# A change to a kernel

A Trainium2 kernel in raw Bass. Each change is traced through the code before it is run; then its result is given, and at the end why.

## The inputs

From the reference program:

~~~python
kernel_name = 'mk_conv_preact_d1_conv_nchw128_r4_7ad01b'
~~~

The reference program's inputs, by name, type and shape:

~~~text
x: float32 [32, 32, 110, 110]
L0_conv_conv_w: float32 [1, 32, 7, 7]
L0_conv_conv_b: float32 [1]
L0_conv_bn_g: float32 [1]
L0_conv_bn_b: float32 [1]
L0_conv_bn_m: float32 [1]
L0_conv_bn_v: float32 [1]
L0_conv_w_qkv: float32 [96, 32]
L0_conv_b_qkv: float32 [96]
L0_conv_w_o: float32 [32, 32]
L0_conv_b_o: float32 [32]
L0_conv_ln1_g: float32 [32]
L0_conv_ln1_b: float32 [32]
L0_conv_w1: float32 [64, 32]
L0_conv_b1: float32 [64]
L0_conv_w2: float32 [32, 64]
L0_conv_b2: float32 [32]
L0_conv_ln2_g: float32 [32]
L0_conv_ln2_b: float32 [32]
~~~

## The kernel

This version passes the check below. Parts that the changes do not touch are left out, as marked.

~~~python
import concourse.bass as bass
from concourse import mybir
from contextlib import ExitStack
def preact_conv_token_attention(
    nc, x, conv_w, conv_b, bn_g, bn_b, bn_m, bn_v, w_qkvT, b_qkv, w_oT, b_o, ln1_g, ln1_b,
    w1T, b1, w2T, b2, ln2_g, ln2_b, pos, const, out,
):
    f32, bf16, fp16, u32 = mybir.dt.float32, mybir.dt.bfloat16, mybir.dt.float16, mybir.dt.uint32
    ALU, ACT, AX = mybir.AluOpType, mybir.ActivationFunctionType, mybir.AxisListType.X
    B, C, H, _ = x.shape
    HW = H * H
    NB = 128 // C
    G = B // NB
    NH, HD = 8, C // 8
    K, HALF = 192, 96
    KS, DIL = 7, 5
    U = 30
    RQ, BLKS, BW = 30, 6, 5 * H
    XI, RT, RING = 4, 7, 40
    IW = RQ * H
    OUT_T, CUT = 11, (3 * H, 2 * H)
    FCH, FL = 32, 379
    PADDED = FCH * FL
    CW, CBLK = 5 * (H + 15), 7 * (55 * (H + 15) + 5)
    BASE, TALL = (0, 8, 15, 23), (8, 7, 8, 7)
    EPS = 1e-5
    TOPK_STEPS = 25
    table = [nc.dram_tensor(f"table{n}", [112 * NB * RQ * 4, C], f32).ap() for n in range(G)]
# ... lines 29 to 34 stand in the diff
        def sb(name, shape, dt=f32):
            return ctx.enter_context(nc.sbuf_tensor(name, shape, dt))
# ... lines 37 to 39 left out
        def raised(name, per=1, step=1):
            s = ctx.enter_context(nc.semaphore(name))
            counted[s.name] = per, step
            return s
        def upto(s, g, k=None):
            per, step = counted[s.name]
            return step * (per * g + (per if k is None else k + 1))
        NCONST = const.shape[1]
        cst = sb("cst", [128, NCONST])
        at = [0]
        def take(p, n):
            v = cst[0:p, at[0]:at[0] + n]
            at[0] += n
            return v
        ident = take(128, 128)
# ... lines 55 to 61 stand in the diff
        first_chunk = take(128, NB)
        tab_base = take(HALF, 8)
        imp_base = take(HALF, 8)
# ... lines 65 to 70 stand in the diff
        wq = sb("wq", [128, 128])
        wk = sb("wk", [128, 128])
        wv = sb("wv", [128, 128])
        wo = sb("wo", [128, 128])
        w1 = sb("w1", [128, 2, 128])
        w2 = sb("w2", [128, 64])
        qk_bias = sb("qk_bias", [128, 2])
# ... lines 78 to 81 left out
        X = sb("X", [128, XI, IW])
        xt = sb("xt", [112, 4, 512])
# ... lines 84 to 88 left out
        mom = sb("mom", [128, G * NB, 6])
        cvr = sb("cvr", [KS * OUT_T, 2, CW])
        y7 = sb("y7", [H, NB, KS, H])
# ... lines 92 to 116 left out
        tok_pos = sb("tok_pos", [HALF, 8, C])
        tok_imp = sb("tok_imp", [HALF, 8])
# ... lines 119 to 133 stand in the diff
        sq = sb("sq", [HALF, 8, C])
        ra = sb("ra", [HALF, 8, C])
        rb = sb("rb", [HALF, 8, C])
        rs = sb("rs", [HALF, 4, 8])
# ... lines 138 to 141 left out
        sc = pb("sc", [128, 2, 512])
        pp = pb("pp", [128, 512])
        ms = pb("ms", [128, 512])
# ... lines 145 to 185 left out
        tokt_ok = raised("tokt_ok")
        tokt_cp = raised("tokt_cp")
# ... lines 188 to 199 stand in the diff
        o_ok = raised("o_ok", 8)
        oa_tr = raised("oa_tr")
# ... lines 202 to 223 left out
        out_w = [raised(f"out_w{i}", 1, 64) for i in range(4)]
        own = {e: ctx.enter_context(nc.semaphore(f"own_{e}")) for e in ("dve", "act", "pool")}
# ... lines 226 to 235 stand in the diff
        def back_bank(g, u):
            return xb if g >= TWO_BANKS and u % 2 else tr
        def at(slot, first, n=1):
            g, k = (slot - first) // U, (slot - first) % U
            return [(g, k)] if k < n and 0 <= g < G else []
# ... lines 241 to 256 stand in the diff
            for r in range(4):
                slot = BASE[b] + 2 * r
                if 2 * r + 1 < TALL[b]:
                    rounds[slot].append((4 * b + r, 0, 2))
# ... lines 261 to 286 left out
        def _(sp):
# ... lines 288 to 312 left out
            sp.dma_start(parts_dram[:, :, :, H:120, :].rearrange("g q b i j -> (g q b) (i j)"),
                         y7[0:G * 3 * NB].rearrange("p b k j -> p (b k j)").bitcast(bf16)[:, 0:10 * H]).then_inc(pad_w, 16)
            sp.dma_start(conv_rows[:, KS * OUT_T * CW:CBLK], zrow[0:2 * NB, 0:CBLK - KS * OUT_T * CW]).then_inc(pad_w, 16)
            for n in range(2):
                sp.dma_start(imp_flat[n].rearrange("(b x) o -> b (x o)", b=NB)[:, HW:PADDED],
                             zrow[0:NB, 0:PADDED - HW]).then_inc(pad_w, 16)
            def table_out(g, u):
                n = U * g + u
                sp.wait_ge(xt_cp, upto(xt_cp, g, u))
                sp.dma_start(table_jn[g][:, 512 * u:512 * u + 512], xt[:, n % 4, :]).then_inc(tab_w[n % 4], 16)
# ... lines 323 to 377 left out
            def imp_load(g):
# ... lines 379 to 384 stand in the diff
                             parts[:].rearrange("p q b j -> p (q b) j")).then_inc(parts_w, 16)
            for s in SLOTS:
# ... lines 387 to 411 left out
                for g, n in at(s, FLAT):
# ... lines 413 to 418 stand in the diff
                sp.wait_ge(out_w[n], upto(out_w[n], 3 * G - 1))
        NL = loads[0]
        @block.tensor
        def _(pe):
            mm = nc.tensor.matmul
            def unit_in(g, u):
# ... lines 425 to 435 left out
                bank = tr if g == 0 and u % 2 else xb
# ... lines 437 to 440 left out
            def conv_part(g, r, first, last_z):
# ... lines 442 to 448 left out
                for z in range(first, last_z):
                    blk_in = 2 * q + z
                    pe.wait_ge(xn_ok, upto(xn_ok, g, 3 * b + blk_in // 2))
                    at0 = BW * blk_in + CUT[0] * half
# ... lines 453 to 457 left out
            sc_read, pp_read, ms_read = ([], []), [], []
            def count(g, k):
                for value in backed[-1:]:
                    pe.wait_ge(res_ok, value)
                pe.wait_ge(cnt_ok, upto(cnt_ok, g, k))
                mm(tr[:, COUNT + k:COUNT + k + 1], blk[:], cnt[:], start=True, stop=True).then_inc(cnt_sum, 1)
                searched.append(upto(small_rd, g, k))
            def unit_back(g, u):
                n = U * g + u
                bank = back_bank(g, u)
                if bank is tr:
                    for value in backed[-1:]:
                        pe.wait_ge(res_ok, value)
                    for value in searched[-1:]:
                        pe.wait_ge(small_rd, value)
                    backed.append(upto(res_ok, g, u))
                else:
                    pe.wait_ge(xt_cp, upto(xt_cp, G - 1))
                    for value in backed_xb[-1:]:
                        pe.wait_ge(res_ok, value)
# ... lines 478 to 482 left out
            def spread(g, u):
# ... lines 484 to 490 left out
                at0 = 4 * H * u % (2 * IW)
                mm(ib[:, 0:4 * H], bones[:], imp_b[:, at0:at0 + 4 * H], start=True, stop=True).then_inc(ib_ok, 1)
            def thresholds(g):
                for value in backed[-1:]:
                    pe.wait_ge(res_ok, value)
                searched.append(upto(small_rd, g, TOPK_STEPS))
                pe.wait_ge(tsel_ok, upto(tsel_ok, g))
                mm(tr[0:H, THR:THR + NB], ones[:, 0:H], tsel[:], start=True, stop=True).then_inc(tb_ok, 1)
            def offsets(g):
                for value in backed[-1:]:
                    pe.wait_ge(res_ok, value)
# ... lines 502 to 504 left out
                mm(tr[0:H, TOTS:TOTS + 8], ones[0:H, 0:H], tot[:], start=True, stop=True).then_inc(off_ok, 1)
            def pick(g):
                pe.wait_ge(hot_ok, upto(hot_ok, g))
                for p in range(2):
                    for sem, value in sc_read[p][-1:]:
                        pe.wait_ge(sem, value)
# ... lines 511 to 516 left out
            def moments_spread(g):
                pe.wait_ge(diag_ok, upto(diag_ok, g))
                for sem, value in pp_read[-1:]:
                    pe.wait_ge(sem, value)
                pp_read.append((tok_ok, upto(tok_ok, g)))
                mm(pp[0:HALF, 0:256], ones[0:C, 0:HALF], diag[:], start=True, stop=True).then_inc(rep_ok, 1)
# ... lines 523 to 529 left out
            def project(g):
                pe.wait_ge(tokt_cp, upto(tokt_cp, g))
                for p in range(2):
# ... lines 533 to 590 stand in the diff
                for sem, value in ms_read[-1:]:
                    pe.wait_ge(sem, value)
                for half in range(2):
                    last = nc.tensor.transpose(ms[:, 256 + HALF * half:256 + HALF * half + HALF],
# ... lines 595 to 603 left out
            def feed(g):
                pe.wait_ge(t1_ok, upto(t1_ok, g))
                for sem, value in ms_read[-1:]:
                    pe.wait_ge(sem, value)
# ... lines 608 to 611 left out
            def feed_in(g):
                pe.wait_ge(t1_cp, upto(t1_cp, g))
                for sem, value in sc_read[1][-1:]:
                    pe.wait_ge(sem, value)
# ... lines 616 to 628 left out
            for s in SLOTS:
                if s == 0:
                    pe.wait_ge(dve_set, upto(dve_set, 0, 1))
                if s == EMBED:
                    pe.wait_ge(ready, 16 * NL)
# ... lines 634 to 654 stand in the diff
                    offsets(g)
                for g, n in at(s, MIX + 1):
                    mix_out(g)
                for g, n in at(s, MIX + 3):
# ... lines 659 to 663 left out
                for g, n in at(s, EMBED + 1):
                    moments_spread(g)
                for g, n in at(s, EMBED + 2):
# ... lines 667 to 675 stand in the diff
                    for part in rounds[n][1:2]:
                        conv_part(g, part[0], part[1], part[2])
                for g, n in at(s, SCORES, U):
                    if n in value_at:
# ... lines 680 to 685 left out
        def _(act):
            mine = [0]
            A = nc.scalar.activation
            def link(ins):
                mine[0] += 1
                ins.then_inc(own["act"], 1)
                act.wait_ge(own["act"], mine[0])
            def unit_in(g, u):
# ... lines 694 to 699 left out
                bank = tr if g == 0 and u % 2 else xb
                nc.scalar.copy(xt[0:H, n % 4, :], bank[0:H, :]).then_inc(xt_cp, 1)
            def round_copy(g, r):
# ... lines 703 to 706 left out
                rows = cvr[:, q, :].rearrange("p (r j) -> p r j", j=H + 15)[:, 3 * half:5 if half else 3, 15:H + 15]
                nc.scalar.copy(rows, cv[0:KS * OUT_T, 0:CUT[half]].rearrange("p (r j) -> p r j", j=H)).then_inc(cv_cp, 1)
            def importance(g):
                act.wait_ge(y_ok, upto(y_ok, g))
                link(A(ge[:].rearrange("p b j -> p (b j)"), yy[:].rearrange("p b j -> p (b j)"), ACT.Gelu,
                       scale=bn[:, 5:6], bias=bn[:, 6:7]))
                A(ge[:], ge[:], ACT.Exp, scale=-1.0).then_inc(gelu_ok, 1)
            def unit_back(g, u):
# ... lines 715 to 718 left out
                for b, at0, w in spans(u):
                    last = A(wgt[:, n % 2, at0:at0 + w], ib[:, at0:at0 + w], ACT.Identity, scale=mom[:, NB * g + b, 2:3],
                             bias=eps_col[:, 1:2])
                last.then_inc(wgt_ok, 1)
            def embed(g):
                act.wait_ge(tokt_ok, upto(tokt_ok, g))
                nc.scalar.copy(tok_t[:], pp[:, 0:K]).then_inc(tokt_cp, 1)
# ... lines 726 to 762 stand in the diff
            def feed(g):
                act.wait_ge(t1_tr, upto(t1_tr, g))
                nc.scalar.copy(act_t[:], ms[:, 256:256 + K]).then_inc(t1_cp, 1)
            def feed_in(g):
                act.wait_ge(h_ok, upto(h_ok, g))
                A(hid[:].rearrange("p a q -> p (a q)"), sc[:, 1, 0:2 * K], ACT.Relu, bias=b1_col[:]).then_inc(h_cp, 1)
# ... lines 769 to 771 left out
            for s in SLOTS:
                if s == 24:
                    act.wait_ge(ready, 16 * NL)
                    link(nc.scalar.mul(qk_bias[:, 0:1], qk_bias[:, 0:1], -HD ** -0.5))
# ... lines 776 to 794 stand in the diff
                for g, n in at(s, 0, U):
# ... lines 796 to 810 left out
        def _(pool):
            gp = nc.gpsimd
            mine = [0]
            def link(ins):
                mine[0] += 1
                ins.then_inc(own["pool"], 1)
                pool.wait_ge(own["pool"], mine[0])
            def normalise(g, b, part):
                m = NB * g + b
                if part == 0:
                    pool.wait_ge(var_ok, upto(var_ok, g, b))
                    gp.tensor_tensor(mom[:, m, 2:3], mom[:, m, 4:5], eps_col[:, 0:1], ALU.pow).then_inc(rstd_ok, 1)
# ... lines 823 to 826 left out
                gp.tensor_scalar(v, v, mom[:, m, 3:4], mom[:, m, 2:3], ALU.add, ALU.mult).then_inc(xn_ok, 1)
            def split(g, n):
# ... lines 829 to 835 left out
                else:
                    gp.tensor_copy(parts[:, 2], im[:]).then_inc(part_ok, 1)
            def gather(g, n):
# ... lines 839 to 847 left out
                k, kind = n // 3, n % 3
# ... lines 849 to 863 stand in the diff
                for b, at0, w in spans(u):
                    v = res[:, first + at0:first + at0 + w]
                    last = gp.tensor_scalar(v, v, 1.0, mom[:, NB * g + b, 0:1], ALU.mult, ALU.add)
# ... lines 867 to 873 left out
            for s in SLOTS:
                if s == 27:
# ... lines 876 to 883 stand in the diff
                    pool.wait_ge(v1_ok, upto(v1_ok, g))
                    gp.tensor_tensor(rs[:, 2, :], rs[:, 1, :], power_in, ALU.pow).then_inc(r1_ok, 1)
# ... lines 886 to 894 stand in the diff
                for g, n in at(s, SCATTER, 4):
# ... lines 896 to 903 left out
        def _(dve):
            v = nc.vector
            mine = [0]
            def post(ins):
                mine[0] += 1
                ins.then_inc(own["dve"], 1)
            def sync():
                dve.wait_ge(own["dve"], mine[0])
            def link(ins):
                post(ins)
                sync()
# ... lines 915 to 921 left out
            def moments(m):
# ... lines 923 to 934 left out
                v.tensor_copy(mom[3 * C:4 * C, m, :], mom[0:C, m, :]).then_inc(var_ok, 1)
# ... lines 936 to 940 left out
            def refine(g, k):
                dve.wait_ge(cnt_sum, upto(cnt_sum, g, k))
                step = 2.0 ** -(k + 1)
                v.tensor_scalar(th[:, 1:2], tr[:, COUNT + k:COUNT + k + 1], K - 0.5, step, ALU.is_ge, ALU.mult).then_inc(small_rd, 1)
# ... lines 945 to 952 left out
            def find_first(g):
                v.tensor_scalar(tsel[:], first_chunk, th[:, 3:4], None, ALU.mult).then_inc(tsel_ok, 1)
# ... lines 955 to 971 left out
            def find_ranks(g):
                dve.wait_ge(off_ok, upto(off_ok, g))
                post(v.tensor_copy(off[:, 0:8], tr[0:H, OFFS:OFFS + 8]))
                v.tensor_scalar(off[:, 8:12], tr[0:H, TOTS:TOTS + 4], -1.0, float(K), ALU.mult, ALU.add).then_inc(small_rd, 1)
# ... lines 976 to 985 left out
            def find_hot(g):
# ... lines 987 to 993 left out
                v.scalar_tensor_tensor(hot[:, NB - 1], iota_k, startend[:, 2 * NB - 1:2 * NB], hot_a[:, NB - 1],
                                       op0=ALU.is_lt, op1=ALU.mult).then_inc(hot_ok, 1)
            def find_rest(g):
# ... lines 997 to 999 left out
                v.scalar_tensor_tensor(im[:].rearrange("p b j -> p (b j)"), gt[:].rearrange("p b j -> p (b j)"), 0.5,
                                       imp[:].rearrange("p b j -> p (b j)"), op0=ALU.is_lt, op1=ALU.mult).then_inc(im_ok, 1)
            def find_index(g, half):
# ... lines 1003 to 1010 left out
                for half in range(2):
                    ks = slice(NB * half, NB * half + NB)
                    rows = sc[0:HALF, half, 0:448].rearrange("p (b j) -> p b j", j=112)[:, :, 110]
# ... lines 1014 to 1023 left out
            def importance_sum(g, b):
                dve.wait_ge(y7_in[b], upto(y7_in[b], g))
                v.reduce_sum(yy[:, b], y7[:, b].rearrange("p k j -> p j k"), AX).then_inc(y_ok, 1)
            def importance(g, n):
# ... lines 1028 to 1031 left out
                v.reciprocal(ge[:, b], yy[:, b]).then_inc(imp_ok, 1)
# ... lines 1033 to 1040 left out
            def embed(g):
# ... lines 1042 to 1046 left out
                for half in range(2):
                    ks = slice(NB * half, NB * half + NB)
                    post(v.tensor_tensor(tok[:, ks], tok_x[:, g % 2, ks], m, ALU.subtract))
                sync()
                for half in range(2):
                    ks = slice(NB * half, NB * half + NB)
                    post(v.tensor_tensor(tok[:, ks], tok[:, ks], r, ALU.mult))
                sync()
                link(v.tensor_tensor(tok[:], tok[:], tok_imp[:].unsqueeze(2).to_broadcast([HALF, 8, C]), ALU.mult))
                v.tensor_tensor(tok[:], tok[:], tok_pos[:], ALU.add).then_inc(tok_ok, 1)
            def value_rows(g):
# ... lines 1058 to 1084 stand in the diff
                    post(v.tensor_tensor(out_v[:, halves[half]], y[:, halves[half]], rep[:, bias], ALU.add))
                sync()
                link(v.tensor_tensor(out_v[:], out_v[:], res_in[:], ALU.add))
# ... lines 1088 to 1100 left out
            def unit_back(g, u):
# ... lines 1102 to 1108 left out
                for b, at0, w in spans(u):
                    last = v.scalar_tensor_tensor(res[:, first + at0:first + at0 + w], back_bank(g, u)[:, at0:at0 + w],
                                                  mom[:, NB * g + b, 0:1], wgt[:, n % 2, at0:at0 + w],
                                                  op0=ALU.subtract, op1=ALU.mult)
# ... lines 1113 to 1119 stand in the diff
            sync()
            v.memset(X[64:128, :, 5 * BW:IW], 0.0).then_inc(x_pad, 1)
            v.memset(vpad[:, :, :, HD:HD + 1], 1.0).then_inc(dve_set, 1)
# ... lines 1123 to 1127 left out
            for z in range(8):
                for s in range(4):
                    low = 4 * (z // 4 * 2 + z % 4) + s - OUT_T * (z // 4) - 3
                    t0, t1 = max(0, low), min(OUT_T - 1, low + KS - 1)
                    if t0 <= t1 and 4 * (z // 4 * 2 + z % 4) + s < 2 * OUT_T:
                        q = slice(C * s, C * s + C)
                        post(v.tensor_copy(w_conv[q, z, :, t0:t1 + 1], w_small[q, :, t0 - low:t1 - low + 1]))
            post(v.tensor_copy(blk[:], blk_f))
# ... lines 1136 to 1141 stand in the diff
                    dve.wait_ge(ready, 16 * NL)
                    link(v.tensor_scalar(bn[:, 7:8], bn[:, 4:5], EPS, None, ALU.add))
                    v.tensor_tensor(bn[:, 6:7], bn[:, 0:1], bn[:, 3:4], ALU.subtract).then_inc(dve_set, 1)
                if s == 29:
# ... lines 1146 to 1148 left out
                    link(v.tensor_scalar(bn[:, 6:7], bn[:, 6:7], bn[:, 5:6], bn[:, 2:3], ALU.mult, ALU.add))
                for g, n in at(s, SEARCH, TOPK_STEPS):
                    count(g, n)
# ... lines 1152 to 1159 stand in the diff
                    if g or b:
                        for k in ((0, 1), (2,), (3,), (4,), (5,), (6, 7))[n]:
# ... lines 1162 to 1207 left out
def constants(H, C, NB, NH, K):
    import numpy as np
    def wide(a):
        a = np.asarray(a, np.float32)
        return np.concatenate([a, np.zeros((128 - a.shape[0], a.shape[1]), np.float32)])
    p = np.arange(128)
    rows = np.arange(H)
# ... lines 1215 to 1221 stand in the diff
        np.arange(12)[:, None] % NB == p[None, :] // C,
    )], axis=1).astype(np.float32)
# ... lines 1224 to 1231 left out
def kernel(**inputs):
# ... lines 1233 to 1237 left out
    B, C, H, _ = a["x"].shape
# ... lines 1239 to 1254 left out
~~~

## The check

Each version is built for the chip and then run in the instruction-level simulator with its race detector on. The run must end, and the outputs must be finite and agree with the reference within bounds. A version can fail by a data race, a semaphore race, a deadlock, NaN or inf, wrong values, a read of memory that it has not written, or a refusal by the build. The simulator fills memory that was never written with NaN and refuses most reads of bytes that still belong to an earlier tile.

## Change 1, to the kernel above

~~~diff
--- before.py
+++ after.py
@@ -29,6 +29,7 @@
     table_jn = [t.rearrange("(j x) c -> j (x c)", j=112) for t in table]
     conv_rows = nc.dram_tensor("conv_rows", [NB * 2, CBLK], f32).ap()
     imp_flat = [nc.dram_tensor(f"imp_flat{n}", [NB * PADDED, 1], f32).ap() for n in range(2)]
+    qk_rows = [nc.dram_tensor(f"qk_rows{n}", [6, 2, 4, 16 * K], bf16).ap() for n in range(G)]
     parts_dram = nc.dram_tensor("parts_dram", [G, 3, NB, 120, H], bf16).ap()
     ctx = ExitStack()
     with ctx:
@@ -55,7 +56,7 @@
         ones = take(128, 128)
         tri = take(H, H)
         blk_f = take(128, 128)
-        head_mask = take(128, NB * NH)
+        head_pick = take(100, 4)
         iota_k = take(H, K)
         slot_col = take(HALF, 2)
         row_cols = take(H, 2)
@@ -65,6 +66,8 @@
         bones_f = take(12, 128)
         blk = sb("blk", [128, 128], fp16)
         bones = sb("bones", [12, 128], bf16)
+        ident_b = sb("ident_b", [HALF, HALF], bf16)
+        sel = sb("sel", [100, 4, HALF], bf16)
         zrow = sb("zrow", [H, H])
         w_conv = sb("w_conv", [128, 8, KS, OUT_T])
         w_small = sb("w_small", [128, KS, KS])
@@ -119,15 +122,16 @@
         diag = sb("diag", [C, 256])
         tok2 = [sb(f"tok{n}", [HALF, 8, C]) for n in range(2)]
         tok_t = sb("tok_t", [128, K])
-        q_t = sb("q_t", [128, K])
-        k_t = sb("k_t", [128, K])
+        qk_f = sb("qk_f", [128, 2, K])
+        qk_p = sb("qk_p", [128, 2, 3, K], bf16)
+        QK = sb("QK", [128, 2, 4 * NB, K], bf16)
         vpad = sb("vpad", [HALF, 2, NB * NH, 8])
-        qm = sb("qm", [128, NH, K])
-        pr = sb("pr", [HALF, 2, NH, K])
-        least = sb("least", [HALF, 2, 2])
-        pt = sb("pt", [HALF, 2, 2, NH, HALF])
-        o_t = sb("o_t", [128, 2, HALF])
-        rden = sb("rden", [HALF, 2, 4])
+        least = sb("least", [HALF, 2, 4, 4])
+        least_p = sb("least_p", [HALF, 4, 64], bf16)
+        least_t = sb("least_t", [100, 2, K], bf16)
+        pt = sb("pt", [HALF, 2, 2, NH // 2, K])
+        o_t = sb("o_t", [128, K])
+        rden = sb("rden", [HALF, NH])
         o_tok = sb("o_tok", [HALF, 2, NB, C])
         act_t = sb("act_t", [128, K])
         hid = sb("hid", [128, 2, K])
@@ -188,12 +192,16 @@
         qkv_ok = raised("qkv_ok")
         qk_cp = raised("qk_cp", 2)
         v_cp = raised("v_cp")
-        qm_ok = raised("qm_ok", 4 * NB)
+        split_ok = raised("split_ok")
+        rows_w = raised("rows_w", 1, 6 * 16)
+        rows_in = raised("rows_in", 1, 18 * 16)
         s_ok = raised("s_ok", 32)
         least_ok = raised("least_ok", 32)
+        lp_ok = raised("lp_ok", NB)
+        lt_tr = raised("lt_tr", NB)
+        lt_cp = raised("lt_cp", NB)
+        st_ok = raised("st_ok", 32)
         e_ok = raised("e_ok", 32)
-        pt_tr = raised("pt_tr", 32)
-        pt_cp = raised("pt_cp", 32)
         pv_ok = raised("pv_ok", 8)
         ot_cp = raised("ot_cp", 8)
         ot_tr = raised("ot_tr", 8)
@@ -226,10 +234,10 @@
         block = ctx.enter_context(nc.Block())
         LOAD, INTO, MOMENTS, NORMAL = -21, -11, -5, (-3, -2, -1)
         TAPS, SUM, GELU, IMP_OUT, FLAT = (10, 17, 25, 31), (13, 20, 28, 33), 34, 36, 38
-        SEARCH, IMP_IN, MASKS, RANKS, PICK, INDEX = 40, 58, 65, 66, 68, 69
-        GATHER, REST, SPLIT, PARTS_OUT = 70, 74, (80, 84, 86), 90
-        EMBED, SCORES = 84, 88
-        MIX, SCATTER, BACK = SCORES + 27, SCORES + 34, SCORES + 40
+        SEARCH, IMP_IN, MASKS, RANKS, PICK, INDEX = 40, 58, 65, 66, 68, 68
+        GATHER, REST, SPLIT, PARTS_OUT = 69, 74, (80, 84, 86), 90
+        EMBED, SCORES = 82, 90
+        MIX, SCATTER, BACK = SCORES + 26, SCORES + 33, SCORES + 38
         IMPB = (BACK - 3, BACK + 1, BACK + 9, BACK + 16)
         SLOTS = range(INTO, U * G + BACK + 1)
         TWO_BANKS = next(g for g in range(G + 1) if U * g + BACK > U * (G - 1) + INTO + U - 1)
@@ -241,16 +249,14 @@
         def images(slot, first, n=1):
             return [(g, b, slot - first - U * g - BASE[b]) for g in range(G) for b in range(NB)
                     if 0 <= slot - first - U * g - BASE[b] < n]
-        score_at, turn_at, value_at, mask_at = {}, {}, {}, {}
-        for v, at0 in enumerate((0, 5, 12, 17)):
-            for d, ks in enumerate(((0, 1), (2,), (3, 4), (5,), (6, 7))):
-                score_at[at0 + d] = [8 * v + k for k in ks]
-            for d, ks in enumerate(((0, 1), (2,), (3,), (4, 5), (6, 7))):
-                turn_at[at0 + 3 + d] = [8 * v + k for k in ks]
+        score_at, turned_at, value_at, least_at, column_at = {}, {}, {}, {}, {}
+        for b in range(NB):
             for d in range(4):
-                value_at[at0 + 6 + d] = (2 * v + d // 2, d % 2)
-                if v:
-                    mask_at[at0 - 2 + d] = 4 * v + d
+                score_at[5 * b + d] = 8 * b + 2 * d, 8 * b + 2 * d + 1
+                turned_at[5 * b + 5 + d] = 8 * b + 2 * d, 8 * b + 2 * d + 1
+                value_at[5 * b + 7 + d] = 2 * b + d // 2, d % 2
+            least_at[5 * b + 3] = b
+            column_at[5 * b + 4] = b
         rounds = [[] for _ in range(U)]
         round_end = {}
         for b in range(NB):
@@ -379,6 +385,21 @@
                 if g:
                     sp.wait_ge(im_ok, upto(im_ok, g - 1))
                 sp.dma_start(imp[:], imp_rows[g % 2]).then_inc(imp_in, 16)
+            def rows_out(g):
+                sp.wait_ge(split_ok, upto(split_ok, g))
+                for n in range(6):
+                    sp.dma_start(qk_rows[g][n].rearrange("a d (x c) -> x (a d) c", c=K), qk_p[:, n // 3, n % 3, :]
+                                 ).then_inc(rows_w, 16)
+            def rows_back(g):
+                sp.wait_ge(rows_w, upto(rows_w, g))
+                if g:
+                    sp.wait_ge(s_ok, upto(s_ok, g - 1))
+                    sp.wait_ge(st_ok, upto(st_ok, g - 1))
+                for t in range(9):
+                    i, j = t // 3, 3 + t % 3
+                    for odd in range(2):
+                        sp.dma_start(QK[64 * odd + 4 * t:64 * odd + 4 * t + 4].rearrange("p n x c -> p n (x c)"),
+                                     qk_rows[g][i:j + 1:j - i, odd].rearrange("n d x -> d n x")).then_inc(rows_in, 16)
             def parts_out(g):
                 sp.wait_ge(part_ok, upto(part_ok, g))
                 sp.dma_start(parts_dram[g, :, :, 0:H, :].rearrange("q b i j -> i (q b) j"),
@@ -413,6 +434,10 @@
                     flat_load(g)
                 for g, n in at(s, IMP_IN):
                     imp_load(g)
+                for g, n in at(s, EMBED + 5):
+                    rows_out(g)
+                for g, n in at(s, EMBED + 7):
+                    rows_back(g)
                 for g, n in at(s, PARTS_OUT):
                     parts_out(g)
             for n in range(4):
@@ -533,58 +558,69 @@
                     for sem, value in sc_read[p][-1:]:
                         pe.wait_ge(sem, value)
                     sc_read[p].append((qk_cp, upto(qk_cp, g, p)))
-                for sem, value in ms_read[-1:]:
-                    pe.wait_ge(sem, value)
-                ms_read.append((v_cp, upto(v_cp, g)))
+                pp_read.append((v_cp, upto(v_cp, g)))
                 mm(sc[:, 0, 0:K], wq[:], tok_t[:], start=True, stop=True)
                 mm(sc[:, 1, 0:K], wk[:], tok_t[:], start=True, stop=True)
                 for half in range(2):
-                    last = mm(ms[0:HALF, 128 * half:128 * half + 128], tok_t[:, HALF * half:HALF * half + HALF], wv[:],
+                    last = mm(pp[0:HALF, 128 * half:128 * half + 128], tok_t[:, HALF * half:HALF * half + HALF], wv[:],
                               start=True, stop=True)
                 last.then_inc(qkv_ok, 1)
-            def scores(g, k):
-                b, half, pair = k // 8, (k // 4) % 2, k % 4
-                if k == 0:
-                    pe.wait_ge(qk_cp, upto(qk_cp, g))
-                if half == 0:
-                    pe.wait_ge(qm_ok, upto(qm_ok, g, 4 * b + pair))
-                for sem, value in sc_read[k % 2][-1:]:
+            def scores(g, j):
+                b, hh, e, half = j // 8, (j // 4) % 2, (j // 2) % 2, j % 2
+                if j == 0:
+                    pe.wait_ge(rows_in, upto(rows_in, g))
+                for sem, value in sc_read[0][-1:]:
                     pe.wait_ge(sem, value)
-                sc_read[k % 2].append((e_ok, upto(e_ok, g, k)))
-                for h in range(2):
-                    last = mm(sc[0:HALF, k % 2, K * h:K * h + K], qm[:, 2 * pair + h, HALF * half:HALF * half + HALF],
-                              k_t[:], start=True, stop=True)
+                sc_read[0].append((least_ok, upto(least_ok, g, j)))
+                rows = slice(64 * e, 64 * e + 36)
+                for n in range(2):
+                    x = 4 * b + 2 * hh + n
+                    last = mm(sc[0:HALF, 0, K * n:K * n + K], QK[rows, 0, x, HALF * half:HALF * half + HALF], QK[rows, 1, x, :],
+                              start=True, stop=True)
                 last.then_inc(s_ok, 1)
-            def turn(g, k):
-                unit, kh, hg = k // 4, (k // 2) % 2, k % 2
-                if k % 4 == 0:
-                    pe.wait_ge(e_ok, upto(e_ok, g, 4 * unit + 3))
-                for sem, value in pp_read[-1:]:
+            def least_turn(g, b):
+                pe.wait_ge(lp_ok, upto(lp_ok, g, b))
+                for sem, value in sc_read[0][-1:]:
                     pe.wait_ge(sem, value)
-                pp_read.append((pt_cp, upto(pt_cp, g, k)))
-                for h in range(4):
-                    last = nc.tensor.transpose(pp[0:HALF, HALF * h:HALF * h + HALF],
-                                               pr[:, unit % 2, 4 * hg + h, HALF * kh:HALF * kh + HALF], ident[0:HALF, 0:HALF])
-                last.then_inc(pt_tr, 1)
+                sc_read[0].append((lt_cp, upto(lt_cp, g, b)))
+                for half in range(2):
+                    last = mm(sc[0:100, 0, HALF * half:HALF * half + HALF],
+                              least_p[:, 2 * half:2 * half + 2].rearrange("p e x -> p (e x)")[:, 0:100], ident_b[:], start=True, stop=True)
+                last.then_inc(lt_tr, 1)
+            def turned(g, j):
+                b, hh, e, kh = j // 8, (j // 4) % 2, (j // 2) % 2, j % 2
+                bank = pp if kh else sc[:, 1]
+                read = pp_read if kh else sc_read[1]
+                if j % 8 == 0:
+                    pe.wait_ge(lt_cp, upto(lt_cp, g, b))
+                for sem, value in read[-1:]:
+                    pe.wait_ge(sem, value)
+                read.append((e_ok, upto(e_ok, g, j)))
+                rows = slice(64 * e, 64 * e + 36)
+                for n in range(2):
+                    x = 4 * b + 2 * hh + n
+                    mm(bank[0:HALF, K * n:K * n + K], QK[rows, 1, x, HALF * kh:HALF * kh + HALF], QK[rows, 0, x, :],
+                       start=True, stop=False)
+                    last = mm(bank[0:HALF, K * n:K * n + K], sel[rows, 2 * hh + n, :], least_t[rows, b % 2, :], start=False, stop=True)
+                last.then_inc(st_ok, 1)
             def values(g, unit):
-                b = unit // 2
+                b, hh = unit // 2, unit % 2
                 if unit == 0:
                     pe.wait_ge(v_cp, upto(v_cp, g))
                 for sem, value in ms_read[-1:]:
                     pe.wait_ge(sem, value)
                 ms_read.append((o_ok, upto(o_ok, g, unit)))
-                pe.wait_ge(pt_cp, upto(pt_cp, g, 4 * unit + 3))
-                for hh in range(2):
-                    for kh in range(2):
-                        for q in range(4):
-                            h = 4 * hh + q
-                            last = mm(ms[32 * q:32 * q + 8, HALF * hh:HALF * hh + HALF], vpad[:, kh, NH * b + h, :],
-                                      pt[:, unit % 2, kh, h, :], start=kh == 0, stop=kh == 1, skip_group_check=True)
+                pe.wait_ge(e_ok, upto(e_ok, g, 4 * unit + 3))
+                for kh in range(2):
+                    for q in range(4):
+                        last = mm(ms[32 * q:32 * q + 8, 0:K], vpad[:, kh, NH * b + 4 * hh + q, :], pt[:, unit % 2, kh, q, :],
+                                  start=kh == 0, stop=kh == 1, skip_group_check=True)
                 last.then_inc(pv_ok, 1)
             def values_turn(g, unit):
                 pe.wait_ge(ot_cp, upto(ot_cp, g, unit))
-                for hh in range(2):
-                    last = nc.tensor.transpose(ms[0:HALF, 256 + 128 * hh:384 + 128 * hh], o_t[:, hh, :], ident)
+                for half in range(2):
+                    last = nc.tensor.transpose(ms[0:HALF, 256 + 128 * half:384 + 128 * half],
+                                               o_t[:, HALF * half:HALF * half + HALF], ident)
                 last.then_inc(ot_tr, 1)
             def mix(g):
                 pe.wait_ge(o_ok, upto(o_ok, g))
@@ -634,21 +670,26 @@
                 for g, n in at(s, INTO, U):
                     unit_in(g, n)
                 for g, n in at(s, SCORES, U):
-                    for k in turn_at.get(n, [])[0:1]:
-                        turn(g, k)
+                    if n in turned_at:
+                        turned(g, turned_at[n][0])
+                for g, n in at(s, SCORES, U):
+                    if n in score_at:
+                        scores(g, score_at[n][0])
                 for g, n in at(s, BACK, U):
                     unit_back(g, n)
                 for g, n in at(s, SCORES, U):
-                    for k in score_at.get(n, [])[0:1]:
-                        scores(g, k)
+                    if n in column_at:
+                        least_turn(g, column_at[n])
+                    if n in turned_at:
+                        turned(g, turned_at[n][1])
                 for g, n in at(s, 0, U):
                     for part in rounds[n][0:1]:
                         conv_part(g, part[0], part[1], part[2])
                 for g, n in at(s, BACK - 1, U):
                     spread(g, n)
                 for g, n in at(s, SCORES, U):
-                    for k in turn_at.get(n, [])[1:2]:
-                        turn(g, k)
+                    if n in score_at:
+                        scores(g, score_at[n][1])
                 for g, n in at(s, MASKS):
                     thresholds(g)
                 for g, n in at(s, RANKS):
@@ -667,9 +708,6 @@
                     tokens_turn(g)
                 for g, n in at(s, EMBED + 3):
                     project(g)
-                for g, n in at(s, SCORES, U):
-                    for k in score_at.get(n, [])[1:2]:
-                        scores(g, k)
                 for g, n in at(s, SEARCH, TOPK_STEPS):
                     count(g, n)
                 for g, n in at(s, 0, U):
@@ -726,37 +764,33 @@
             def project(g):
                 act.wait_ge(qkv_ok, upto(qkv_ok, g))
                 if g:
-                    act.wait_ge(qm_ok, upto(qm_ok, g - 1))
-                    act.wait_ge(s_ok, upto(s_ok, g - 1))
-                A(q_t[:], sc[:, 0, 0:K], ACT.Identity, scale=-HD ** -0.5, bias=qk_bias[:, 0:1]).then_inc(qk_cp, 1)
-                A(k_t[:], sc[:, 1, 0:K], ACT.Identity, bias=qk_bias[:, 1:2]).then_inc(qk_cp, 1)
-            def exps(g, k):
-                unit, pair = k // 4, k % 4
-                act.wait_ge(least_ok, upto(least_ok, g, k))
-                if pair == 0 and unit >= 2:
-                    act.wait_ge(pt_tr, upto(pt_tr, g, 4 * (unit - 2) + 3))
-                elif pair == 0 and g:
-                    act.wait_ge(pt_tr, upto(pt_tr, g - 1))
-                for h in range(2):
-                    last = A(pr[:, unit % 2, 2 * pair + h, :], sc[0:HALF, k % 2, K * h:K * h + K], ACT.Exp,
-                             scale=-1.0, bias=least[:, k % 2, h:h + 1])
-                last.then_inc(e_ok, 1)
-            def turn(g, k):
-                unit, kh, hg = k // 4, (k // 2) % 2, k % 2
-                act.wait_ge(pt_tr, upto(pt_tr, g, k))
-                if k % 4 == 0 and unit >= 2:
+                    act.wait_ge(split_ok, upto(split_ok, g - 1))
+                A(qk_f[:, 0], sc[:, 0, 0:K], ACT.Identity, scale=-HD ** -0.5, bias=qk_bias[:, 0:1]).then_inc(qk_cp, 1)
+                A(qk_f[:, 1], sc[:, 1, 0:K], ACT.Identity, bias=qk_bias[:, 1:2]).then_inc(qk_cp, 1)
+            def least_turn(g, b):
+                act.wait_ge(lt_tr, upto(lt_tr, g, b))
+                if b >= 2:
+                    act.wait_ge(st_ok, upto(st_ok, g, 8 * (b - 2) + 7))
+                elif g:
+                    act.wait_ge(st_ok, upto(st_ok, g - 1, 8 * (b + 2) + 7))
+                nc.scalar.copy(least_t[:, b % 2, :], sc[0:100, 0, 0:K]).then_inc(lt_cp, 1)
+            def exps(g, j):
+                unit, e, kh = j // 4, (j // 2) % 2, j % 2
+                act.wait_ge(st_ok, upto(st_ok, g, j))
+                if j % 4 == 0 and unit >= 2:
                     act.wait_ge(pv_ok, upto(pv_ok, g, unit - 2))
-                elif k % 4 == 0 and g:
+                elif j % 4 == 0 and g:
                     act.wait_ge(pv_ok, upto(pv_ok, g - 1))
-                nc.scalar.copy(pt[:, unit % 2, kh, 4 * hg:4 * hg + 4, :],
-                               pp[0:HALF, 0:4 * HALF].rearrange("p (h q) -> p h q", q=HALF)).then_inc(pt_cp, 1)
+                bank = pp if kh else sc[:, 1]
+                A(pt[:, unit % 2, kh, e:4:2, :], bank[0:HALF, 0:2 * K].rearrange("p (h q) -> p h q", q=K), ACT.Exp,
+                  scale=-1.0).then_inc(e_ok, 1)
             def values(g, unit):
                 act.wait_ge(pv_ok, upto(pv_ok, g, unit))
                 if unit:
                     act.wait_ge(ot_tr, upto(ot_tr, g, unit - 1))
                 elif g:
                     act.wait_ge(ot_tr, upto(ot_tr, g - 1))
-                nc.scalar.copy(o_t[:], ms[:, 0:2 * HALF].rearrange("p (a q) -> p a q", a=2)).then_inc(ot_cp, 1)
+                nc.scalar.copy(o_t[:], ms[:, 0:K]).then_inc(ot_cp, 1)
             def mix(g):
                 act.wait_ge(oa_tr, upto(oa_tr, g))
                 nc.scalar.copy(act_t[:], ms[:, 256:256 + K]).then_inc(oa_cp, 1)
@@ -776,19 +810,14 @@
                 for g, n in at(s, INTO, U):
                     unit_in(g, n)
                 for g, n in at(s, SCORES, U):
-                    for k in turn_at.get(n, [])[0:1]:
-                        turn(g, k)
-                for g, n in at(s, SCORES, U):
-                    for k in score_at.get(n, [])[0:1]:
-                        exps(g, k)
+                    if n in turned_at:
+                        exps(g, turned_at[n][0])
+                    if n in column_at:
+                        least_turn(g, column_at[n])
+                    if n in turned_at:
+                        exps(g, turned_at[n][1])
                 for g, n in at(s, BACK - 1, U):
                     unit_back(g, n)
-                for g, n in at(s, SCORES, U):
-                    for k in turn_at.get(n, [])[1:2]:
-                        turn(g, k)
-                for g, n in at(s, SCORES, U):
-                    for k in score_at.get(n, [])[1:2]:
-                        exps(g, k)
                 for g, n in at(s, SCORES, U):
                     if n in value_at and value_at[n][1] == 0:
                         values(g, value_at[n][0])
@@ -849,15 +878,25 @@
                 dst, src = ((tok_x[:, g % 2, k, :], table[g]), (tok_imp[:, k:k + 1], imp_flat[g % 2]), (tok_pos[:, k, :], pos))[kind]
                 gp.indirect_dma_start(dst, None, src, bass.IndirectOffsetOnAxis(ap=idx[:, g % 2, kind, k:k + 1], axis=0)
                                       ).then_inc(tok_in, 16)
-            def masked(g, j):
-                b, pair = j // 4, j % 4
-                if j == 0:
-                    pool.wait_ge(qk_cp, upto(qk_cp, g, 0))
+            def split_qk(g):
+                pool.wait_ge(qk_cp, upto(qk_cp, g))
+                if g:
+                    pool.wait_ge(rows_w, upto(rows_w, g - 1))
+                link(gp.tensor_copy(qk_p[:, :, 0, :], qk_f[:]))
+                link(gp.tensor_tensor(qk_f[:], qk_f[:], qk_p[:, :, 0, :], ALU.subtract))
+                link(gp.tensor_copy(qk_p[:, :, 1, :], qk_f[:]))
+                gp.tensor_tensor(qk_p[:, :, 2, :], qk_f[:], qk_p[:, :, 1, :], ALU.subtract).then_inc(split_ok, 1)
+            def split_least(g, b):
+                pool.wait_ge(least_ok, upto(least_ok, g, 8 * b + 7))
                 if b:
-                    pool.wait_ge(s_ok, upto(s_ok, g, 8 * (b - 1) + 4 + pair))
-                for h in range(2 * pair, 2 * pair + 2):
-                    last = gp.tensor_scalar(qm[:, h, :], q_t[:], head_mask[:, NH * b + h:NH * b + h + 1], 1.0, ALU.mult, ALU.mult)
-                last.then_inc(qm_ok, 1)
+                    pool.wait_ge(lt_tr, upto(lt_tr, g, b - 1))
+                elif g:
+                    pool.wait_ge(lt_tr, upto(lt_tr, g - 1))
+                m = least[:, b % 2]
+                link(gp.tensor_copy(least_p[:, :, 0:4], m))
+                link(gp.tensor_tensor(m, m, least_p[:, :, 0:4], ALU.subtract))
+                link(gp.tensor_copy(least_p[:, :, 4:8], m))
+                gp.tensor_tensor(least_p[:, :, 8:12], m, least_p[:, :, 4:8], ALU.subtract).then_inc(lp_ok, 1)
             def finish(g, u):
                 pool.wait_ge(res_ok, upto(res_ok, g, u))
                 first = 4 * H * ((U * g + u) % (RING // 4))
@@ -876,8 +915,8 @@
                     pool.wait_ge(dve_set, upto(dve_set, 0, 2))
                     gp.tensor_tensor(bn[:, 7:8], bn[:, 7:8], eps_col[0:H, 0:1], ALU.pow).then_inc(bn_rstd, 1)
                 for g, n in at(s, SCORES, U):
-                    if n in mask_at:
-                        masked(g, mask_at[n])
+                    if n in least_at:
+                        split_least(g, least_at[n])
                 for g, n in at(s, BACK, U):
                     finish(g, n)
                 for g, n in at(s, MIX + 2):
@@ -886,9 +925,8 @@
                 for g, n in at(s, MIX + 6):
                     pool.wait_ge(v2_ok, upto(v2_ok, g))
                     gp.tensor_tensor(rs[:, 2, :], rs[:, 1, :], power_in, ALU.pow).then_inc(r2_ok, 1)
-                for g, n in at(s, EMBED + 3):
-                    for j in range(4):
-                        masked(g, j)
+                for g, n in at(s, EMBED + 4):
+                    split_qk(g)
                 for g, n in at(s, GATHER, 12):
                     gather(g, 2 * n)
                     gather(g, 2 * n + 1)
@@ -1058,27 +1096,32 @@
                 dve.wait_ge(qkv_ok, upto(qkv_ok, g))
                 for half in range(2):
                     last = v.tensor_tensor(vpad[:, half, :, 0:HD],
-                                           ms[0:HALF, 128 * half:128 * half + 128].rearrange("p (h d) -> p h d", d=HD),
+                                           pp[0:HALF, 128 * half:128 * half + 128].rearrange("p (h d) -> p h d", d=HD),
                                            rep[:, 0].rearrange("p b (h d) -> p (b h) d", d=HD), ALU.add)
                     if half == 0:
                         post(last)
                 last.then_inc(v_cp, 1)
-            def least_of(g, k):
-                dve.wait_ge(s_ok, upto(s_ok, g, k))
-                if k >= 2:
-                    dve.wait_ge(e_ok, upto(e_ok, g, k - 2))
-                elif g:
-                    dve.wait_ge(e_ok, upto(e_ok, g - 1))
-                v.tensor_reduce(least[:, k % 2], sc[0:HALF, k % 2, 0:2 * K].rearrange("p (h q) -> p h q", q=K),
-                                AX, ALU.min).then_inc(least_ok, 1)
+            def least_of(g, j):
+                b, hh, e, half = j // 8, (j // 4) % 2, (j // 2) % 2, j % 2
+                dve.wait_ge(s_ok, upto(s_ok, g, j))
+                if j % 8 == 0 and b >= 2:
+                    dve.wait_ge(lp_ok, upto(lp_ok, g, b - 2))
+                elif j % 8 == 0 and g:
+                    dve.wait_ge(lp_ok, upto(lp_ok, g - 1, b + 2))
+                v.tensor_reduce(least[:, b % 2, 2 * half + e, 2 * hh:2 * hh + 2],
+                                sc[0:HALF, 0, 0:2 * K].rearrange("p (h q) -> p h q", q=K), AX, ALU.min).then_inc(least_ok, 1)
             def values(g, unit):
-                b, half = unit // 2, unit % 2
+                b, hh = unit // 2, unit % 2
                 dve.wait_ge(ot_tr, upto(ot_tr, g, unit))
                 o = ms[0:HALF, 256:512].rearrange("p (h d) -> p h d", d=32)
-                link(v.reciprocal(rden[:].rearrange("p a h -> p (a h)"), o[:, :, HD]))
-                v.tensor_tensor(o_tok[:, half, b].rearrange("p (h d) -> p h d", d=HD), o[:, :, 0:HD],
-                                rden[:].rearrange("p a h -> p (a h)").unsqueeze(2).to_broadcast([HALF, NH, HD]),
-                                ALU.mult).then_inc(o_ok, 1)
+                link(v.reciprocal(rden[:], o[:, :, HD]))
+                for half in range(2):
+                    h = slice(4 * half, 4 * half + 4)
+                    last = v.tensor_tensor(o_tok[:, half, b, 16 * hh:16 * hh + 16].rearrange("p (h d) -> p h d", d=HD), o[:, h, 0:HD],
+                                           rden[:, h].unsqueeze(2).to_broadcast([HALF, 4, HD]), ALU.mult)
+                    if half == 0:
+                        post(last)
+                last.then_inc(o_ok, 1)
             halves = slice(0, NB), slice(NB, 2 * NB)
             def norm_first(y, bias, res_in, out_v):
                 for half in range(2):
@@ -1113,7 +1156,7 @@
                     if at0 + w < 4 * H:
                         post(last)
                 last.then_inc(res_ok, 1)
-            for w in (ms, w_conv, wq, wk, wv, wo, w1, w2, y7, vpad, zrow, xt, mom, cvr, rs):
+            for w in (ms, least_p, w_conv, wq, wk, wv, wo, w1, w2, y7, vpad, zrow, xt, mom, cvr, rs):
                 post(v.memset(w[:], 0.0))
             post(v.memset(eps_col[:, 0:1], -0.5))
             post(v.memset(eps_col[:, 1:2], 1.0))
@@ -1136,6 +1179,10 @@
             for b in range(NB):
                 post(v.tensor_copy(cs[:, b, 110:112], row_cols))
             sync()
+            post(v.tensor_copy(ident_b[:], ident[0:HALF, 0:HALF]))
+            for n in range(4):
+                post(v.tensor_copy(sel[:, n, :], head_pick[:, n:n + 1].to_broadcast([100, HALF])))
+            sync()
             v.tensor_copy(bones[:], bones_f).then_inc(dve_set, 1)
             for s in SLOTS:
                 if s == 26:
@@ -1152,8 +1199,8 @@
                 for g, n in at(s, BACK, U):
                     unit_back(g, n)
                 for g, n in at(s, SCORES, U):
-                    for k in score_at.get(n, [])[0:2]:
-                        least_of(g, k)
+                    for j in score_at.get(n, ()):
+                        least_of(g, j)
                 for g, n in at(s, SEARCH, TOPK_STEPS):
                     refine(g, n)
                 for g, b, n in images(s, INTO, 6):
@@ -1215,7 +1262,7 @@
     slots = np.arange(96)
     return np.concatenate([wide(a) for a in (
         np.eye(128), np.ones((128, 128)), rows[:, None] < rows[None, :], p[:, None] // 32 == p[None, :] // 32,
-        (p[:, None] // (C // NH)) == np.arange(NB * NH)[None, :], np.tile(np.arange(K), (H, 1)),
+        -1.0 * ((p[:, None] % 64 < 12) & (p[:, None] % 4 == np.arange(4)[None, :])), np.tile(np.arange(K), (H, 1)),
         np.stack([slots, slots + 96], 1),
         np.stack([rows, 4 * (rows // 20 * 5 + rows % 5) + rows % 20 // 5], 1), p[:, None] == 32 * np.arange(NB)[None, :],
         np.tile(np.tile(np.arange(NB), 2) * 120, (96, 1)), np.tile(np.tile(np.arange(NB), 2) * 32 * 379, (96, 1)),
~~~

### Trace

1. The hunks in order.
   - New DRAM `qk_rows`, bf16, one per group. The constant `head_mask` becomes `head_pick` (100 x 4).
   - New `ident_b`, `sel`, `qk_f`, `qk_p`, `QK`, `least_p`, `least_t`. `least`, `pt`, `o_t`, `rden` are reshaped; `q_t`, `k_t`, `qm`, `pr` go.
   - Semaphores: `qm_ok`, `pt_tr`, `pt_cp` out; `split_ok`, `rows_w`, `rows_in`, `lp_ok`, `lt_tr`, `lt_cp`, `st_ok` in.
   - Slots: INDEX 68, GATHER 69, EMBED 82, SCORES 90, MIX 116, SCATTER 123, BACK 128 as before. New tables for scores, columns, turned scores.
   - SP: `rows_out`, `rows_back`. PE: V moves from `ms` to `pp`; `scores`, `least_turn`, `turned`, `values` are rewritten. ACT, Pool and DVE have matching halves. The constants follow.

2. Space. Per partition QK takes 2·16·192·2 = 12288 bytes, `qk_f` 1536, `qk_p` 2304, `sel` 768, `least_t` 768, `least_p` 512, with small rest. Gone are `pr` 12288, `qm` 6144, `q_t` and `k_t` 1536. `pt` stays 12288. The total shrinks.

3. Does the DRAM round trip place heads correctly? C=32, NB=4, HD=4. Partition p = 32b+4h+d. The view `"a d (x c) -> x (a d) c"` has 16 x 8 x 192, so p = 8x+4a+d, giving x = 4b+h//2 and a = h%2. The source is [128,192] and the target [16,8,192], both 24576 elements in the same order; the printed lines do not tell how the builder takes unequal ranks. `rows_back`: t=0 gives i=0, j=3, step 3; t=4 gives 1 and 4; t=8 gives 2 and 5. Each picks one q piece and one k piece, both [4,2,3072]. Partitions 0..35 and 64..99 are filled, exactly the rows read by `slice(64 * e, 64 * e + 36)`. All nine piece products are present.

4. DMA counts. `rows_w` steps 96 = 6·16, `rows_in` 288 = 18·16, and each is awaited only at its full total, which the Trainium skill states is the point where data has landed. `split_qk` g waits `rows_w` g-1 before rewriting `qk_p`. `rows_back` g waits `s_ok` and `st_ok` of g-1 before rewriting QK. PE waits `rows_in` at j=0, and later reads follow it.

5. Scores arithmetic. Head is 4hh+2n+e with x = 4b+2hh+n, matching h//2. The minimum goes to `least[:, b % 2, 2*half+e, 2*hh:2*hh+2]`, so index m = 2hh+n. `least_p[:, 2*half:2*half+2]` flattened has 128 columns; the first 100 give row 64e+4·piece+m. Columns 12..63 come from the new memset, so `least_t` rows 12..35 and 76..99 are zero, not NaN. `head_pick` is -1 where p%64<12 and p%4==m, so the accumulated product is -S minus its minimum, and Exp with scale -1 gives the softmax numerator.

6. Accumulation. In `turned`, n=0 opens, adds and closes before n=1 opens. The Trainium skill says a starting matmul clears bits, not data, over the bank; the closed first half keeps its sums. `values` opens four groups together, but at partitions 0, 32, 64, 96, one quadrant each.

7. Row tiles. e=0 contracts at partition 0, e=1 at 64, with 36 rows each. Could two row tiles write one bank at once? Scores j=1 to j=2 switches tile, but j=2 waits `least_ok` of j=1. Turned j=2 on `sc[:, 1]` waits `e_ok` of j=0, and j=3 on `pp` waits j=1. Within a call all operands share one tile. No overlap.

8. Does `project` overwrite `pp` without a wait on `pp_read`? It only appends `v_cp`. For g it runs at 30g+85, which is n=25 of the previous group; its last turned is n=23, slot 30g+83. `moments_spread` in that slot comes later in the queue and waits `pp_read[-1]`, i.e. `e_ok` 31. `project` then waits `tokt_cp`, ACT's copy out of `pp`. The bank is free. The next writer, turned j=1, waits `v_cp`.

9. `vpad` is rewritten after `qkv_ok` g. Previous unit 7 is read at n=24, earlier in the PE queue; matmuls complete in program order per the Trainium skill, so `qkv_ok` covers that read.

10. Slot tables. Scores b: 5b..5b+3; least 5b+3; column 5b+4; turned 5b+5..5b+8; values 5b+7..5b+10. Trips: b=0 column 4, turned 5; b=2 column 14, turned 15; b=3 turned to 23, values to 25, MIX at 26. No key collides. Unit 2b needs j=8b+3, issued at 5b+6, before 5b+7.

11. Buffer reuse. `least` b%2: DVE at b>=2 waits `lp_ok` b-2, and b=0 of g waits (g-1, 2). `least_p`: Pool waits `lt_tr` b-1. `least_t`: ACT waits `st_ok` 8(b-2)+7. `pt`: ACT waits `pv_ok` unit-2. `qk_f`: ACT waits `split_ok` g-1. Each names the last reader.

12. Can a slot cycle arise? At n=3 Pool waits least j=7; DVE waits PE's second `scores`, which stands behind `conv_part`. That waits `xn_ok`, raised at -3..-1 before the image's base, in earlier Pool slots. `pick` of g+1 falls at n=8 and waits `least_ok` 15. DVE's `find_index` now shares slot 68 with it; the printed DVE loop has only `count` before `least_of`, so the index code follows it. The position of `find_hot` is in left-out lines. SP at 87 waits Pool at 86, which waits ACT and PE at 85; nothing there needs a later SP slot.

13. Output. `ms[:, 0:K]` is copied whole; in the first group rows 8..31 of each quadrant hold the initial memset, and the V product no longer writes there. The transpose gives column 32q+d per half; `rden` index is 4·half+q, and `o_tok` columns 16hh+4q+d match head 4hh+q. `ident_b` and `sel` are posted and synced before the `dve_set` that PE awaits.

14. The riskiest access is `project` writing `pp`, closed by `tokt_cp` behind `moments_spread`'s wait. Remaining doubt lies in the unequal-rank DMA and the left-out slot order around 68. No printed line leads to a failure, so the forecast is a pass.

Verdict before the run: it passes the check (chance of passing: 77 in 100).

### Result

The version passed the check. It also gave the right result on a Trainium2 chip.

## Why change 1 passed

A near version failed with a data race:

~~~text
PsumBankConflict: PSUM bank conflict (core 0): PE WRITE(sc) and the earlier PE WRITE(sc) both use PSUM bank 4, partitions 0-31, and nothing orders them: the earlier instruction is PE instruction #664 and engine PE is only synchronized with PE instructions through #654. PSUM collision: two Tensor Engine matmuls from different row tiles (stationary operands at SBUF partitions 0 and 64, tiling mode 64x128) write the same PSUM bank quadrant (partitions 0-95 and 0-95) without ordering. The PE array runs different row tiles of one tiling mode concurrently; on trn2 this is NRT error 1004 (PSUM_COLLISION) at 4 or more fp32 columns per matmul and silently wrong sums at 1-2 columns.
[cut]
~~~

From that version to this one (the hunks that bear on the fault; 10 others are left out):

~~~diff
--- before.py
+++ after.py
@@ -68,5 +68,5 @@
         bones = sb("bones", [12, 128], bf16)
         ident_b = sb("ident_b", [HALF, HALF], bf16)
-        sel = sb("sel", [24, NH, HALF], bf16)
+        sel = sb("sel", [100, 4, HALF], bf16)
         zrow = sb("zrow", [H, H])
         w_conv = sb("w_conv", [128, 8, KS, OUT_T])
@@ -127,7 +127,7 @@
         QK = sb("QK", [128, 2, 4 * NB, K], bf16)
         vpad = sb("vpad", [HALF, 2, NB * NH, 8])
-        least = sb("least", [HALF, 2, 2, NH])
-        least_p = sb("least_p", [HALF, 2, 3, NH], bf16)
-        least_t = sb("least_t", [24, 2, K], bf16)
+        least = sb("least", [HALF, 2, 4, 4])
+        least_p = sb("least_p", [HALF, 4, 64], bf16)
+        least_t = sb("least_t", [100, 2, K], bf16)
         pt = sb("pt", [HALF, 2, 2, NH // 2, K])
         o_t = sb("o_t", [128, K])
@@ -559,15 +559,13 @@
                         pe.wait_ge(sem, value)
                     sc_read[p].append((qk_cp, upto(qk_cp, g, p)))
-                for sem, value in ms_read[-1:]:
-                    pe.wait_ge(sem, value)
-                ms_read.append((v_cp, upto(v_cp, g)))
+                pp_read.append((v_cp, upto(v_cp, g)))
                 mm(sc[:, 0, 0:K], wq[:], tok_t[:], start=True, stop=True)
                 mm(sc[:, 1, 0:K], wk[:], tok_t[:], start=True, stop=True)
                 for half in range(2):
-                    last = mm(ms[0:HALF, 128 * half:128 * half + 128], tok_t[:, HALF * half:HALF * half + HALF], wv[:],
+                    last = mm(pp[0:HALF, 128 * half:128 * half + 128], tok_t[:, HALF * half:HALF * half + HALF], wv[:],
                               start=True, stop=True)
                 last.then_inc(qkv_ok, 1)
             def scores(g, j):
-                b, pair, half = j // 8, (j // 2) % 4, j % 2
+                b, hh, e, half = j // 8, (j // 4) % 2, (j // 2) % 2, j % 2
                 if j == 0:
                     pe.wait_ge(rows_in, upto(rows_in, g))
@@ -575,8 +573,9 @@
                     pe.wait_ge(sem, value)
                 sc_read[0].append((least_ok, upto(least_ok, g, j)))
-                for e in range(2):
-                    r = slice(64 * e, 64 * e + 36)
-                    last = mm(sc[0:HALF, 0, K * e:K * e + K], QK[r, 0, 4 * b + pair, HALF * half:HALF * half + HALF],
-                              QK[r, 1, 4 * b + pair, :], start=True, stop=True)
+                rows = slice(64 * e, 64 * e + 36)
+                for n in range(2):
+                    x = 4 * b + 2 * hh + n
+                    last = mm(sc[0:HALF, 0, K * n:K * n + K], QK[rows, 0, x, HALF * half:HALF * half + HALF], QK[rows, 1, x, :],
+                              start=True, stop=True)
                 last.then_inc(s_ok, 1)
             def least_turn(g, b):
@@ -586,9 +585,9 @@
                 sc_read[0].append((lt_cp, upto(lt_cp, g, b)))
                 for half in range(2):
-                    last = mm(sc[0:24, 0, HALF * half:HALF * half + HALF], least_p[:, half].rearrange("p a h -> p (a h)"),
-                              ident_b[:], start=True, stop=True)
+                    last = mm(sc[0:100, 0, HALF * half:HALF * half + HALF],
+                              least_p[:, 2 * half:2 * half + 2].rearrange("p e x -> p (e x)")[:, 0:100], ident_b[:], start=True, stop=True)
                 last.then_inc(lt_tr, 1)
             def turned(g, j):
-                b, pair, kh = j // 8, (j // 2) % 4, j % 2
+                b, hh, e, kh = j // 8, (j // 4) % 2, (j // 2) % 2, j % 2
                 bank = pp if kh else sc[:, 1]
                 read = pp_read if kh else sc_read[1]
@@ -598,9 +597,10 @@
                     pe.wait_ge(sem, value)
                 read.append((e_ok, upto(e_ok, g, j)))
-                for e in range(2):
-                    r = slice(64 * e, 64 * e + 36)
-                    mm(bank[0:HALF, K * e:K * e + K], QK[r, 1, 4 * b + pair, HALF * kh:HALF * kh + HALF],
-                       QK[r, 0, 4 * b + pair, :], start=True, stop=False)
-                    last = mm(bank[0:HALF, K * e:K * e + K], sel[:, 2 * pair + e, :], least_t[:, b % 2, :], start=False, stop=True)
+                rows = slice(64 * e, 64 * e + 36)
+                for n in range(2):
+                    x = 4 * b + 2 * hh + n
+                    mm(bank[0:HALF, K * n:K * n + K], QK[rows, 1, x, HALF * kh:HALF * kh + HALF], QK[rows, 0, x, :],
+                       start=True, stop=False)
+                    last = mm(bank[0:HALF, K * n:K * n + K], sel[rows, 2 * hh + n, :], least_t[rows, b % 2, :], start=False, stop=True)
                 last.then_inc(st_ok, 1)
             def values(g, unit):
~~~

The easiest place to break was `scores`. QK holds even heads at partitions 0..35 and odd heads at 64..99, so stationary operands come from two row tiles.

The rule comes from the Trainium skill and the message: TensorE writes from different row tiles of one tiling mode may not share a PSUM bank quadrant unordered.

The near version ran `for e in range(2)` inside one call, with `r = slice(64 * e, 64 * e + 36)`. Rows 0 and 64 both wrote `sc[0:HALF, 0, ...]` with no wait between them. The message names operands at partitions 0 and 64, bank 4, partitions 0-95 and `sc`; that is likely this pair, although `turned` had the same loop.

Here `e` is fixed per call and `n` selects two heads of one parity. The row tile changes only between calls: `scores` j=2 first waits on `sc_read[0]`, which is `least_ok` of j=1. `turned` waits for the last recorded reader of its bank, which for j=2 and j=3 is the `e_ok` of j=0 and j=1. `sel[rows, ...]` and `least_t[rows, ...]` now sit on the same rows as QK, where the 24-row versions always started at partition 0. The chip run was also right.

The trace in hindsight. Step 7 decided it: it asked the row-tile question and closed it with `least_ok` and `e_ok`, which is what the near version lacked inside a call.

Step 12 is false in "has only `count` before `least_of`": the printed context also has `unit_back(g, n)` between them. The slot order inferred from it still stands.

Steps 12 and 13 leaned partly on left-out lines: the place of `find_hot`, and what else writes rows 8..31 of `ms`. Step 14 called `project` writing `pp` the riskiest access; the near run points to step 7's place instead. The result settles the unequal-rank DMA and the order around slot 68.

To carry over. When contraction rows are moved to partitions 0 and 64, check that consecutive matmuls of one tiling mode into one PSUM bank quadrant either share a row tile, the accumulating partner included, or have a wait (here on the bank's reader) or an explicit drain between them.
